# A change to a kernel

A Trainium2 kernel in raw Bass. Each change is traced through the code before it is run; then its result is given, and at the end why.

## The inputs

The reference program's inputs, by name, type and shape:

~~~text
L0_attn_x: float32 [16, 1024, 256]
L0_attn_q_w: float32 [256, 256]
L0_attn_q_b: float32 [256]
L0_attn_k_w: float32 [256, 256]
L0_attn_k_b: float32 [256]
L0_attn_v_w: float32 [256, 256]
L0_attn_v_b: float32 [256]
L0_attn_o_w: float32 [256, 256]
L0_attn_o_b: float32 [256]
L0_ffn_w_gate: float32 [704, 256]
L0_ffn_w_up: float32 [704, 256]
L0_ffn_w_down: float32 [256, 704]
L0_c: float32 [16, 256]
L0_wmod: float32 [256, 1536]
~~~

## The kernel

This version passes the check below. Parts that the changes do not touch are left out, as marked.

~~~python
import math
from contextlib import ExitStack
import concourse.bass as bass
from concourse import mybir
ALU = mybir.AluOpType
ACT = mybir.ActivationFunctionType
AX = mybir.AxisListType
F32 = mybir.dt.float32
BF16 = mybir.dt.bfloat16
I32 = mybir.dt.int32
U32 = mybir.dt.uint32
P = 128
BANK = 512
B, S, D = 16, 1024, 256
H, HD = 16, 16
G = 4
NG = H // G
T = S // P
C = D // P
FF = 704
FH = FF // 2
GU = 2 * FF // P
FC = -(-FF // P)
BLOCK = 16
EPS = 1e-5
SPLIT = 6 * HD
KS = SPLIT + 6
KT = KS + 3
Q_PARTS = (0, 0, 0, 1, 1, 2)
K_PARTS = (0, 1, 2, 0, 1, 0)
VW = HD + 1
MASKED = -3.0e38
MAGIC = 1.5 * 2.0 ** 22
BELOW = 1.0 - 2.0 ** -24
RSQRT_GUESS = float(0x5F3759DF)
UNITS = (("q", 0), ("k", 0), ("q", 1), ("k", 1))
PART_SLOT = (0, 1, 2, 0)
P_SLOTS = 3
NPAIR = T // 2
JOBS = NPAIR + T
STEPS = [(kt, c) for kt in range(T) for c in range(2) if c == 1 or kt < T // 2]
NS = len(STEPS)
DIAGONAL = [s for s, (kt, c) in enumerate(STEPS) if c == kt // (T // 2)]
def span(s):
    kt, c = STEPS[s]
    q0 = max(kt * P, c * BANK)
    return q0, (c + 1) * BANK - q0
class Plan:
    SPAN = 215.0
    RINGS = {"A": ("PE", "ACT"), "D": ("PE", "DVE"), "Q": ("DVE", "POOL")}
    def __init__(self):
        self.jobs, self.order = {}, {e: [] for e in ("PE", "ACT", "DVE", "POOL", "SP")}
    def add(self, engine, event, cost, due, *after, lag=0.06, ring=None, takes=None, lock=None):
        self.jobs[engine, event] = (cost, due, [a for a in after if a], lag, ring, takes, lock)
    def settle(self):
        done, free = {}, {e: 0.0 for e in self.order}
        filled = {r: [] for r in self.RINGS}
        emptied = {r: 0 for r in self.RINGS}
        gone = {r: [] for r in self.RINGS}
        held = None
        left = dict(self.jobs)
        while left:
            best = None
            for key, (cost, due, after, lag, ring, takes, lock) in left.items():
                if any(a in left for a in after):
                    continue
                t = max([free[key[0]]] + [done[a] for a in after if a in done])
                if ring:
                    n = len(filled[ring])
                    if n - emptied[ring] >= 2:
                        continue
                    if n >= 2:
                        t = max(t, gone[ring][n - 2])
                    if ring == "A" and held is not None and (lock is None or lock[0] != held):
                        continue
                if takes and filled[takes][emptied[takes]:emptied[takes] + 1] != [key[1]]:
                    continue
                rank = (max(t, free[key[0]] + 0.05), due)
                if best is None or rank < best[0]:
                    best = (rank, key, t)
            assert best, sorted(left)[:20]
            _, key, t = best
            cost, due, after, lag, ring, takes, lock = left.pop(key)
            engine, event = key
            free[engine] = t + cost
            done[key] = t + cost + lag
            self.order[engine].append(event)
            if ring:
                filled[ring].append(event)
                if lock:
                    held = None if lock[1] else lock[0]
            if takes:
                emptied[takes] += 1
                gone[takes].append(done[key])
        self.length = max(free.values())
        self.rings = filled
        return self
def plan(here, prev, nxt):
    p = Plan()
    L = p.SPAN
    def pe(event, cost, due, *after, ring, on, takes_cost, then=(), lock=None):
        p.add("PE", event, cost, due, *after, lag=0.22, ring=ring, lock=lock)
        p.add(on, event, takes_cost, due, ("PE", event), *then, takes=ring)
    def follow(name, *event):
        return (name, event) if (name, event) in p.jobs else None
    if prev:
# ... lines 107 to 150 left out
        last, n = None, 0
# ... lines 152 to 178 left out
                pe(("TR", c, hf), 0.45, 0.08 * L + c, ("DVE", ("N3", 0)), ("DVE", ("N3", 1)), ("PE", ("O", NPAIR - 1)) if prev else None,
                   ring="A", on="ACT", takes_cost=0.8)
        last = None
        for u in range(4):
            for hf in range(2):
                due = (0.12 + 0.12 * u) * L
                pe(("U", u, hf), 1.73, due, ("ACT", ("TR", 0, hf)), ("ACT", ("TR", 1, hf)), last, ring="A", on="ACT", takes_cost=0.7,
                   then=(("POOL", ("SPL", u - 2)),) if u >= 2 else ())
                last = ("PE", ("U", u, hf))
            p.add("POOL", ("SPL", u), 6.4, due, ("ACT", ("U", u, 0)), ("ACT", ("U", u, 1)), ("POOL", ("SPL", u - 1)) if u else None,
                  *((("SP", ("MOVE", 0, g)) for g in (0, 1)) if u == 3 else ()))
        for u, g in ((0, 0), (1, 0), (0, 1), (1, 1), (2, 2), (3, 2), (2, 3), (3, 3)):
            p.add("SP", ("MOVE", u, g), 3.9, (g + 1) * L / NG, ("POOL", ("SPL", u)),
                  ("PE", ("T", g, NS - 1, G - 1)) if here else None,
                  ("SP", ("TOP", g + 1)) if here and g + 1 < NG else None, lag=6.0)
        for v in range(2):
            pe(("V", v), 3.45, L, ("ACT", ("TR", 0, 1)), ("ACT", ("TR", 1, 1)), ("ACT", ("T", NG - 1, NS - 1, G - 1)) if here else None,
               ("PE", ("V", 0)) if v else None, ring="D", on="DVE", takes_cost=1.25,
               then=(("PE", ("PV", NG - 1, NS - 1)),) if here else ())
    last, n = None, 0
    for g in range(1 if here else NG, (NG if nxt else NG - 1) + 1):
        for i in range(G):
            for qt in range(T):
                w = (qt + 1) * P
                due = L * n / (NG * G * T) - 8.0 if here else 10.0
                pe(("S", g, i, qt), 0.42e-3 * w + 0.02, due, last, *((("SP", ("MOVE", u, 0)) for u in (0, 1)) if g == NG else ()),
                   ring="D", on="DVE", takes_cost=0.2 + 1.042e-3 * w,
                   then=(("DVE", ("SM", g - 1)),) if (i, qt) == (0, 0) and ("DVE", ("SM", g - 1)) in p.jobs else ())
                last = ("PE", ("S", g, i, qt))
                n += 1
        p.add("DVE", ("SM", g), 1.4, due, ("DVE", ("S", g, G - 1, T - 1)), follow("DVE", "MT", g - 1))
        pe(("MT", g), 0.07, due, ("DVE", ("SM", g)), ring="D", on="DVE", takes_cost=0.25)
        p.add("SP", ("TOP", g), 0.7, due - 30.0, ("DVE", ("MT", g)), lag=4.0)
    return p.settle()
SETUP = ([("CT",)] + [("MM", n) for n in range(3)] + [("MC",)]
         + [("WT", n) for n in range(-(-GU // 2))] + [("WD", m, k) for m in range(C) for k in range(2)])
SETUP_A = [e for e in SETUP if e[0] in ("CT", "MC", "WT", "WD")]
SETUP_D = [e for e in SETUP if e[0] == "MM"]
PLANS = {"start": plan(False, False, True), "first": plan(True, False, True), "each": plan(True, True, True),
         "last": plan(True, True, False), "tail": plan(False, True, False)}
ROUNDS = B - 2
class Ring:
    def __init__(self, name):
        jobs = {s: list(PLANS[s].rings[name]) for s in PLANS}
        jobs["start"] = (SETUP_A if name == "A" else SETUP_D) + jobs["start"]
        self.places = {s: {e: n for n, e in enumerate(jobs[s])} for s in jobs}
        self.bases, n = {}, 0
        for s in jobs:
            self.bases[s] = n
            n += len(jobs[s]) * (ROUNDS if s == "each" else 1)
        assert len(jobs["each"]) % 2 == 0
        self.per = len(jobs["each"])
        self.at("start", 0)
    def at(self, section, i):
        self.place, self.base, self.i = self.places[section], self.bases[section], i if section == "each" else 0
        return self
    def number(self, event):
        return self.base + self.place[event]
    def index(self, event):
        return self.i * self.per + self.number(event)
    def slot(self, event):
        return self.number(event) % 2
STEP_COST = {"O": 2, "LR": 11, "XA": 2, "XR": 3, "XQ": 3, "HR": 3, "HQ": 3, "N1": 2, "N2": 11, "SM": 3, "ON": 1}
class Tally:
    def __init__(self):
        self.n, self.base, self.i, self.each = 0, 0, 0, 0
    def at(self, section, i):
        self.base += self.n + (self.each * (ROUNDS - 1) if section == "last" else 0)
        self.n, self.i = 0, i if section == "each" else 0
        self.each = sum(STEP_COST.get(e[0], 0) for e in PLANS["each"].order["DVE"])
        return self
    def up(self):
        self.n += 1
    def now(self):
        return self.i * self.each + (self.base + self.n)
def hold(eng, passed, sem, value):
    eng.wait_ge(sem, value)
    if not isinstance(value, int):
        eng.sem_inc(passed, 1)
LAST_TURN = {s: [[e for e in PLANS[s].order["ACT"] if e[0] == "TR" and e[2] == hf][-1] for hf in range(2)]
             for s in PLANS if ("TR", 0, 0) in PLANS[s].order["ACT"]}
def adaln_block(nc, x, wq, bq, wk, bk, wv, bv, wo, bo, w_gu, w_down, cond, w_mod, out):
    start_slope = 2.0 ** (-8.0 / H)
    slopes = [start_slope * start_slope ** i for i in range(H)]
    rows_dram = nc.dram_tensor("rows_dram", (B, 4 * D), F32).ap()
    with ExitStack() as ctx:
        def sb(name, shape, dt=F32):
            return ctx.enter_context(nc.sbuf_tensor(name, shape, dt))
        def sem(name):
            return ctx.enter_context(nc.semaphore(name))
        d_ring = ctx.enter_context(nc.psum_tensor("d_ring", [P, 2, 2 * BANK], F32))
        a_ring = ctx.enter_context(nc.psum_tensor("a_ring", [P, 2, BANK], F32))
        o_acc = ctx.enter_context(nc.psum_tensor("o_acc", [P, 2 * BANK], F32))
        qa = [sb(f"qa{g}", [P, G, S], BF16) for g in range(NG)]
        ka = [sb(f"ka{g}", [P, G, S], BF16) for g in range(NG)]
# ... lines 274 to 279 left out
        qk = [xa_flat[:, n * S:(n + 1) * S] for n in range(2)]
        xr = sb("xr", [P, T, D])
        featT = sb("featT", [P, C, S])
        oT = sb("oT", [P, S])
        otok = sb("otok", [P, T, D])
        ga_row = sb("ga_row", [P, D])
        ffn_rows = sb("ffn_rows", [P, 3, D])
        cb_row, sb_row, gb_row = (ffn_rows[:, n, :] for n in range(3))
        obg = sb("obg", [P, D])
        xb = [sb(f"xb{n}", [P, 2 * D]) for n in range(2)]
        xqT = [sb(f"xqT{n}", [P, C, 2 * P]) for n in range(2)]
        hid = [sb(f"hid{n}", [P, FC * P]) for n in range(2)]
        tm = [sb(f"tm{n}", [P, FF]) for n in range(2)]
        hqT = [sb(f"hqT{n}", [P, FC, P]) for n in range(2)]
        delta = [sb(f"delta{n}", [P, D]) for n in range(2)]
        wqT, wkT, wvT, woT, wog = (sb(n, [P, C, D]) for n in ("wqT", "wkT", "wvT", "woT", "wog"))
        wguT = sb("wguT", [P, C, 2 * FF])
        wdT = sb("wdT", [P, FC, D])
        bqc, bkc = sb("bqc", [P, C]), sb("bkc", [P, C])
        bv_row, bo_row = sb("bv_row", [P, D]), sb("bo_row", [P, D])
        modc = sb("modc", [P, 2 * C, B])
        mask = sb("mask", [P, S], BF16)
        maskT = sb("maskT", [P, P], BF16)
        ident, identb = sb("ident", [P, P]), sb("identb", [P, P], BF16)
        stats = sb("stats", [P, T, 6])
        mv, rs = ([sb(f"{n}{k}", shape) for k in range(2)] for n, shape in (("mv", [P, T, 2]), ("rs", [P, T])))
        ve, tn = sb("ve", [P, T]), sb("tn", [P, T])
        top = sb("top", [P, G * T])
        top_rest = sb("top_rest", [P, G * T])
        top_parts = sb("top_parts", [P, 3, G * T], BF16)
        topT = [sb(f"topT{n}", [3 * G * T, P], BF16) for n in range(2)]
        rden = [sb(f"rden{n}", [P, T, G]) for n in range(2)]
        amax, inv = ({k: sb(n + k, [P, w // BLOCK]) for k, w in (("X", 2 * D), ("H", FF))} for n in ("amax", "inv"))
        scales = {k: [sb(f"scale{k}{n}", [P, w // BLOCK]) for n in range(2)] for k, w in (("X", 2 * D), ("H", FF))}
        tiniest = sb("tiniest", [P, FF // BLOCK])
        w_mod_sb = qa[0][:, 0:3, :].rearrange("p a n -> p (a n)").bitcast(F32)
        w_mod_sb2 = qa[1][:, 0:3, :].rearrange("p a n -> p (a n)").bitcast(F32)
        wraw = xr[:, :, :].rearrange("p t f -> p (t f)")
        wraw2 = otok[:, :, :].rearrange("p t f -> p (t f)")
        c_sb = arena[0:B, 0:D]
        csT = arena[:, D:D + C * B].rearrange("p (c n) -> p c n", c=C)
        mod = arena[0:B, 2 * D:8 * D].rearrange("p (a f) -> p a f", a=6)
        gate_abs = arena[0:B, 8 * D:9 * D]
# ... lines 323 to 329 left out
        d_full, d_free = sem("d_full"), sem("d_free")
# ... lines 331 to 345 left out
        sp_passed, act_passed, pool_passed, dve_passed = (sem(n) for n in ("sp_passed", "act_passed", "pool_passed", "dve_passed"))
# ... lines 347 to 351 left out
        mod_ready, static_rows, wq_ready = (sem(n) for n in ("mod_ready", "static_rows", "wq_ready"))
        def d_slot(ring, event):
            return d_ring[:, ring.slot(event), :]
        def a_slot(ring, event):
            return a_ring[:, ring.slot(event), :]
        def quantised(section, p, event):
            jobs = [e for e in PLANS[section].order["DVE"] if e[0] in ("XQ", "HQ")]
            return p * JOBS + (jobs.index(event) + 1)
        def sections(eng, run):
            run("start", None, 0)
            run("first", 0, 0)
            with eng.Fori(0, ROUNDS) as i:
                run("each", i + 1, i)
            run("last", B - 1, 0)
            run("tail", B, 0)
        block = ctx.enter_context(nc.Block())
        @block.sync
        def _(sp):
# ... lines 370 to 382 left out
            for dst, src in ((bv_row, bv), (bo_row, bo)):
                sp.dma_start(dst[:, :], src.broadcast_to((P, D))).then_inc(w_in[2], 16)
            sp.wait_ge(tiny_set, 1)
            sp.dma_start(slope_col[SPLIT:KS, :], slope_row[0:1, 0:6, :]).then_inc(slope_in, 16)
            sp.dma_start(is_a[SPLIT:KS, :], slope_row[0:1, 6, 0:6]).then_inc(slope_in, 16)
            sp.dma_start(is_b[SPLIT:KS, :], slope_row[0:1, 7, 0:6]).then_inc(slope_in, 16)
            sp.wait_ge(mod_ready, 1)
            for n, src in enumerate((2, 4, 3, 5)):
# ... lines 391 to 398 left out
            def batch_tiles(a, b, r):
                return a[bass.ds(b, 1)].rearrange("o (t p) f -> p (o t) f", p=P)[:, 2 * r:2 * r + 2, :]
            def run(section, b, i):
# ... lines 402 to 405 left out
                for e in PLANS[section].order["SP"]:
                    kind = e[0]
                    if kind == "GROW":
                        if section != "first":
                            hold(sp, sp_passed, wog_ready, b)
                        sp.dma_start(ga_row[:, :], rows_dram[bass.ds(b, 1), 0:D].broadcast_to((P, D))).then_inc(ga_in, 16)
                    elif kind == "FROW":
                        if section != "first":
# ... lines 414 to 416 left out
                    elif kind == "XIN":
# ... lines 418 to 420 left out
                        else:
                            sp.wait_ge(a_full, Ring("A").at("start", 0).index(("WD", C - 1, 1)) + 1)
                        sp.dma_start(xr[:, 2 * r:2 * r + 2, :], batch_tiles(x, b, r)).then_inc(xr_in[r], 16)
                    elif kind == "OUT":
# ... lines 425 to 443 left out
                    elif kind == "TOP":
                        g = e[1]
                        hold(sp, sp_passed, d_free, Dr.index(("MT", g)) + 1)
                        sp.dma_start(qa[g % NG][KS:KT, :, :], topT[g % 2][:, :]).then_inc(top_in[g % NG], 16)
            sections(sp, run)
            for r in range(NPAIR):
# ... lines 450 to 452 left out
        def _(pe):
            A, Dr = Ring("A"), Ring("D")
            def open_a(e, *read):
                done = max([A.number(e) - 1] + [A.number(r) + 1 for r in read])
                if done > 0:
                    pe.wait_ge(a_free, A.i * A.per + done)
                return a_slot(A, e)
            def open_d(e):
                if Dr.number(e) >= 2:
                    pe.wait_ge(d_free, Dr.index(e) - 1)
                return d_slot(Dr, e)
            def setup():
                for e in SETUP:
# ... lines 466 to 473 left out
                    elif kind == "MM":
# ... lines 475 to 477 left out
                        for c, w in enumerate((w_mod_sb, w_mod_sb2)):
                            mm = pe.matmul(ps[0:B, 0:BANK], csT[:, c, :], w[:, e[1] * BANK:(e[1] + 1) * BANK],
                                           start=(c == 0), stop=(c == C - 1))
                        mm.then_inc(d_full, 1)
                    elif kind == "MC":
                        ps = open_a(e)
# ... lines 484 to 508 left out
            def run(section, b, i):
# ... lines 510 to 513 left out
                for e in PLANS[section].order["PE"]:
# ... lines 515 to 522 left out
                        mm = pe.matmul(ps[:, 0:w], ka[g][0:KT, h, kt * P:(kt + 1) * P], qa[g][0:KT, h, q0:q0 + w],
                                       start=True, stop=s not in DIAGONAL, skip_group_check=True)
                        if s in DIAGONAL:
                            mm = pe.matmul(ps[:, 0:P], identb[:, :], maskT[:, :], start=False, stop=True,
                                           skip_group_check=True)
                        mm.then_inc(a_full, 1)
                    elif kind == "PV":
                        _, g, s = e
                        kt, c = STEPS[s]
                        q0, w = span(s)
                        if s == 0:
                            if g == 0:
                                pe.wait_ge(va_ready, b + 1)
                            pe.wait_ge(o_free, (b * NG + g) * 2 + 2)
                        pe.wait_ge(a_free, A.index(("T", g, s, G - 1)) + 1)
                        for h in range(G):
                            mm = pe.matmul(o_acc[32 * h:32 * h + VW, q0:q0 + w], va[:, kt, g * G + h, :],
                                           probs[:, s % P_SLOTS, h, 0:w], start=(kt == 0),
                                           stop=(kt == (c + 1) * (T // 2) - 1), skip_group_check=True)
                        mm.then_inc(pv_done, 1)
                    elif kind == "S":
                        _, g, h, qt = e
                        w = (qt + 1) * P
                        ps = open_d(e)
                        if h == 0 and qt == 0:
                            gg = g % NG
                            for u in (2 * (gg // 2), 2 * (gg // 2) + 1):
                                pe.wait_ge(part_in[u, gg], (n if g == NG else b) * 96 + 96)
                        for a in range(0, w, BANK):
                            z = min(w, a + BANK)
                            mm = pe.matmul(ps[:, a:z], qa[g % NG][0:KS, h, qt * P:(qt + 1) * P],
                                           ka[g % NG][0:KS, h, a:z], start=True, stop=True)
                        mm.then_inc(d_full, 1)
                    elif kind == "MT":
                        ps = open_d(e)
                        pe.wait_ge(top_ready, (b * NG + e[1] if section != "start" else 0) + 1)
                        pe.transpose(ps[0:3 * G * T, 0:P // 2].bitcast(BF16),
                                     top_parts[:, :, :].rearrange("p a n -> p (a n)"), identb[:, :]).then_inc(d_full, 1)
                    elif kind == "ON":
                        ps = open_d(e)
                        pe.wait_ge(o_free, ((p if e[1] == NG - 1 else b) * NG + e[1]) * 2 + 4)
                        for t in range(T):
                            mm = pe.transpose(ps[:, t * P:(t + 1) * P], oT[:, t * P:(t + 1) * P], ident[:, :])
                        mm.then_inc(d_full, 1)
                    elif kind == "TR":
                        _, c, hf = e
                        ps = open_a(e)
                        pe.wait_ge(xn_ready, n * 2 + (hf + 1))
                        for t in range(4):
                            mm = pe.transpose(ps[:, t * P:(t + 1) * P], xa[:, 4 * hf + t, c * P:(c + 1) * P], ident[:, :])
                        mm.then_inc(a_full, 1)
                    elif kind == "U":
                        _, u, hf = e
# ... lines 576 to 582 left out
                    elif kind == "V":
                        ps = open_d(e)
                        pe.wait_ge(a_free, A.index(LAST_TURN[section][e[1]]) + 1)
                        for t in range(4):
                            for c in range(C):
                                mm = pe.matmul(ps[:, t * D:(t + 1) * D], featT[:, c, (4 * e[1] + t) * P:(4 * e[1] + t + 1) * P],
                                               wvT[:, c, :], start=(c == 0), stop=(c == C - 1))
                        mm.then_inc(d_full, 1)
                    elif kind == "OT":
                        _, c, hf = e
                        ps = open_a(e)
                        pe.wait_ge(d_free, Dr.index(("ON", NG - 1)) + 1)
                        for t in range(4):
                            mm = pe.transpose(ps[:, t * P:(t + 1) * P], otok[:, 4 * hf + t, c * P:(c + 1) * P], ident[:, :])
                        mm.then_inc(a_full, 1)
                    elif kind == "O":
# ... lines 599 to 603 left out
                        for j in range(2):
                            t = 2 * e[1] + j
                            for c in range(C):
                                mm = pe.matmul(ps[:, j * D:(j + 1) * D], featT[:, c, t * P:(t + 1) * P], wog[:, c, :],
                                               start=(c == 0), stop=(c == C - 1))
                        mm.then_inc(d_full, 1)
                    elif kind == "XT":
                        r = e[1]
# ... lines 612 to 619 left out
                    elif kind in ("GA", "UP"):
# ... lines 621 to 628 left out
                        else:
                            ps = open_d(e)
                            for k in range(2):
                                for c in range(C):
                                    mm = pe.matmul(ps[:, k * BANK:k * BANK + FH], src[:, c, :],
                                                   wguT[:, c, FF + k * FH:FF + (k + 1) * FH],
                                                   start=(c == 0), stop=(c == C - 1))
                            mm.then_inc(d_full, 1)
                    elif kind == "HT":
                        _, t, k = e
# ... lines 639 to 644 left out
                    elif kind == "DN":
# ... lines 646 to 648 left out
                        for c in range(FC):
                            mm = pe.matmul(ps[:, 0:D], hqT[t % 2][:, c, :], wdT[:, c, :], start=(c == 0), stop=(c == FC - 1))
                        mm.then_inc(d_full, 1)
            pe.wait_ge(w_in[2], 16 * 8)
            setup()
            sections(pe, run)
        @block.scalar
        def _(act):
            A, Dr = Ring("A"), Ring("D")
            def setup():
                for e in SETUP_A:
# ... lines 660 to 665 left out
                    elif kind == "MC":
                        for g in range(NG):
                            act.wait_ge(pos_ready, 1)
                            act.wait_ge(ones_set, g + 1)
                            nc.scalar.copy(ka[g][SPLIT:KS, :, :],
                                           pos_a[SPLIT:KS, :].unsqueeze(1).broadcast_to((6, G, S))).then_inc(key_rows, 1)
                        act.wait_ge(a_full, full)
                        nc.scalar.copy(modc[:, :, :], ps[:, 0:2 * C * B].rearrange("p (c n) -> p c n", n=B)).then_inc(a_free, 1)
# ... lines 674 to 689 left out
            def run(section, b, i):
# ... lines 691 to 693 left out
                for e in PLANS[section].order["ACT"]:
                    kind = e[0]
                    if kind == "CO":
                        act.wait_ge(pv_done, (b * NG + (e[1] + 1)) * NS)
                        for c in range(2):
                            nc.scalar.copy(oT[:, c * BANK:(c + 1) * BANK], o_acc[:, c * BANK:(c + 1) * BANK]).then_inc(o_free, 1)
                        continue
                    ps = a_slot(A, e)
# ... lines 702 to 711 left out
                    elif kind == "TR":
# ... lines 713 to 715 left out
                        nc.scalar.activation(featT[:, c, hf * BANK:(hf + 1) * BANK], ps[:, :], ACT.Identity,
                                             bias=modc[:, C + c, at_n], scale=modc[:, c, at_n]).then_inc(a_free, 1)
                    elif kind == "U":
                        _, u, hf = e
# ... lines 720 to 724 left out
                        nc.scalar.activation(qk[u % 2][:, hf * BANK:(hf + 1) * BANK], ps[:, :], ACT.Identity,
                                             bias=bias[:, m:m + 1], scale=factor).then_inc(a_free, 1)
                    elif kind == "OT":
                        _, c, hf = e
                        act.wait_ge(a_full, full)
                        nc.scalar.copy(featT[:, c, hf * BANK:(hf + 1) * BANK], ps[:, :]).then_inc(a_free, 1)
                    elif kind == "XT":
                        act.wait_ge(a_full, full)
# ... lines 733 to 742 left out
                                       ps[:, 0:nch * P].rearrange("p (c n) -> p c n", n=P)).then_inc(a_free, 1)
            act.wait_ge(w_in[0], 48)
            nc.scalar.activation(c_sb[:, :], c_sb[:, :], ACT.Silu).then_inc(cs_ready, 1)
            act.wait_ge(w_in[2], 16 * 8)
            nc.scalar.mul(bqc[:, :], bqc[:, :], 1.0 / math.sqrt(HD)).then_inc(cs_ready, 1)
            act.wait_ge(cs_ready, 2)
            setup()
            act.wait_ge(o_clear, 1)
            act.sem_inc(o_free, 2)
            sections(act, run)
        @block.gpsimd
        def _(pool):
            A, Dr = Ring("A"), Ring("D")
            nc.gpsimd.memset(ident[:, :], 0.0).then_inc(mask_set, 1)
            nc.gpsimd.memset(identb[:, :], 0.0).then_inc(mask_set, 1)
            nc.gpsimd.memset(mask[:, :], 0.0).then_inc(mask_set, 1)
            nc.gpsimd.memset(maskT[:, :], 0.0).then_inc(mask_set, 1)
            pool.wait_ge(mask_set, 4)
            for m in (ident, identb):
                nc.gpsimd.affine_select(out=m[:, :], in_=m[:, :], compare_op=ALU.not_equal, fill=1.0, base=0,
                                        pattern=[[-1, P]], channel_multiplier=1).then_inc(ident_set, 1)
            nc.gpsimd.affine_select(out=mask[:, S - P:S], in_=mask[:, S - P:S], compare_op=ALU.is_ge, fill=MASKED, base=0,
                                    pattern=[[-1, P]], channel_multiplier=1).then_inc(ident_set, 1)
            nc.gpsimd.affine_select(out=maskT[:, :], in_=maskT[:, :], compare_op=ALU.is_ge, fill=MASKED, base=0,
                                    pattern=[[1, P]], channel_multiplier=-1).then_inc(ident_set, 1)
            nc.gpsimd.memset(wdT[:, FC - 1, :], 0.0).then_inc(pool_set, 1)
            for n, (dst, base, pattern) in enumerate(((pos_a, -S // 2, [[P, T], [0, P]]), (pos_b, 0, [[0, T], [1, P]]))):
                pool.wait_ge(pool_set, n + 1)
                nc.gpsimd.iota(dst[SPLIT:KS, :].rearrange("p (t n) -> p t n", t=T), pattern=pattern, base=base,
                               channel_multiplier=0, allow_small_or_imprecise_dtypes=True).then_inc(pool_set, 1)
            pool.wait_ge(pool_set, 3)
            nc.gpsimd.memset(ones[SPLIT:KS, :], 1.0).then_inc(pool_set, 1)
            pool.wait_ge(pool_set, 4)
            for g in range(NG):
                nc.gpsimd.memset(ka[g][SPLIT:KT, :, :], 1.0).then_inc(ones_set, 1)
                pool.wait_ge(ones_set, g + 1)
            for m in range(2):
                nc.gpsimd.memset(hid[m][:, FF:FC * P], 0.0).then_inc(pad_clear, 1)
            def split(u, n):
                dst = parts[PART_SLOT[u]]
                if u == 3:
                    for g in (0, 1):
                        pool.wait_ge(part_in[0, g], n * 96 + 96)
# ... lines 786 to 789 left out
                for hf in range(2):
                    hold(pool, pool_passed, a_free, A.index(("U", u, hf)) + 1)
                nc.gpsimd.tensor_scalar(dst[:, 0, :], qk[u % 2], 1.0, 1.0, ALU.mult, ALU.mult).then_inc(high_done, 1)
                pool.wait_ge(high_done, n * 4 + (u + 1))
                nc.gpsimd.tensor_tensor(qk[u % 2], qk[u % 2], dst[:, 0, :], ALU.subtract).then_inc(rest_done, 1)
                hold(pool, pool_passed, rest_done, n * 4 + (u + 1))
                nc.gpsimd.tensor_scalar(dst[:, 1, :], qk[u % 2], 1.0, 1.0, ALU.mult, ALU.mult).then_inc(mid_done, 1)
                pool.wait_ge(mid_done, n * 4 + (u + 1))
                nc.gpsimd.tensor_tensor(dst[:, 2, :], qk[u % 2], dst[:, 1, :], ALU.subtract).then_inc(split_done, 1)
            def run(section, b, i):
                A.at(section, i)
# ... lines 801 to 803 left out
                for e in PLANS[section].order["POOL"]:
# ... lines 805 to 807 left out
                    elif kind == "OB":
                        pool.wait_ge(ga_in, b * 16 + 16)
                        if section != "first":
                            pool.wait_ge(folded, b * NPAIR)
                        nc.gpsimd.tensor_tensor(obg[:, :], bo_row[:, :], ga_row[:, :], ALU.mult).then_inc(obg_ready, 1)
                    elif kind == "WG":
                        if section != "first":
                            pool.wait_ge(d_full, Dr.index(("O", NPAIR - 1)) + 1)
                        nc.gpsimd.tensor_tensor(wog[:, :, :], woT[:, :, :],
                                                ga_row[:, :].unsqueeze(1).broadcast_to((P, C, D)), ALU.mult).then_inc(wog_ready, 1)
                    elif kind == "FOLD":
                        t = 2 * e[1]
                        pool.wait_ge(obg_ready, b + 1)
                        pool.wait_ge(xr_in[e[1]], b * 16 + 16)
                        nc.gpsimd.tensor_tensor(xr[:, t:t + 2, :], xr[:, t:t + 2, :],
                                                obg[:, :].unsqueeze(1).broadcast_to((P, 2, D)), ALU.add).then_inc(folded, 1)
                    elif kind in ("XQ", "HQ"):
                        done = quantised(section, p, e)
# ... lines 826 to 829 left out
                        pool.wait_ge(rounded, done)
                        nc.gpsimd.tensor_tensor(u, u, m, ALU.subtract).then_inc(gridded, 1)
                        pool.wait_ge(gridded, done)
                        blocks = u.rearrange("p (n k) -> p n k", k=BLOCK)
                        nc.gpsimd.tensor_tensor(blocks, blocks, sc.unsqueeze(2).broadcast_to((P, w // BLOCK, BLOCK)),
                                                ALU.mult).then_inc(quant_done, 1)
                    elif kind == "RES":
                        t = e[1]
                        pool.wait_ge(d_free, Dr.index(("DN", t)) + 1)
                        nc.gpsimd.tensor_tensor(xr[:, t, :], xr[:, t, :], delta[t % 2][:, :], ALU.add).then_inc(x2_done, 1)
            sections(pool, run)
        @block.vector
        def _(dve):
            A, Dr = Ring("A"), Ring("D")
            steps = Tally()
            def step(ins, alone=False):
                ins.then_inc(vector_step, 1)
                steps.up()
                if alone:
                    hold(dve, dve_passed, vector_step, steps.now())
                else:
                    dve.wait_ge(vector_step, steps.now())
            def rsqrt(k):
                var, y = mv[k][:, :, 1], rs[k][:, :]
                v, a = ve[:, :], tn[:, :]
                step(nc.vector.tensor_scalar(v, var, EPS, None, ALU.add))
                step(nc.vector.tensor_scalar(y.bitcast(I32), v.bitcast(I32), -0.5, RSQRT_GUESS, ALU.mult, ALU.add))
                for _ in range(3):
                    step(nc.vector.tensor_tensor(a, y, y, ALU.mult))
                    step(nc.vector.scalar_tensor_tensor(out=a, in0=a, scalar=-0.5, in1=v, op0=ALU.mult, op1=ALU.mult))
                    step(nc.vector.scalar_tensor_tensor(out=y, in0=a, scalar=1.5, in1=y, op0=ALU.add, op1=ALU.mult))
            def moments(k, src, t0, n):
                for t in range(t0, t0 + n):
                    ins = nc.vector.bn_stats(stats[:, t, :], src[:, t, :])
                step(ins, alone=True)
                for t in range(t0, t0 + n):
                    ins = nc.vector.bn_aggr(mv[k][:, t, :], stats[:, t, :])
                step(ins)
            blocks = lambda ap: ap.rearrange("p (n k) -> p n k", k=BLOCK)
            spread = lambda ap: ap.unsqueeze(2).broadcast_to((P, ap.shape[-1], BLOCK))
            def block_scales(src, am, sc, iv):
                step(nc.vector.tensor_reduce(am, blocks(src), AX.X, ALU.max, apply_absolute_value=True))
                step(nc.vector.scalar_tensor_tensor(out=sc, in0=am, scalar=1.0 / 6.0, in1=tiniest[:, 0:am.shape[-1]],
                                                    op0=ALU.mult, op1=ALU.max))
                step(nc.vector.reciprocal(iv, sc))
            def round_to_grid(u, iv, m):
                step(nc.vector.scalar_tensor_tensor(out=blocks(u), in0=blocks(u), scalar=BELOW, in1=spread(iv),
                                                    op0=ALU.mult, op1=ALU.mult))
                step(nc.vector.tensor_scalar(m.bitcast(U32), u.bitcast(U32), 0x7F800000, None, ALU.bitwise_and))
                step(nc.vector.tensor_scalar(m, m, 1.0, MAGIC, ALU.max, ALU.mult))
                return nc.vector.tensor_tensor(u, u, m, ALU.add)
            def quantise(tile, n):
                nb = n // BLOCK
                m, am, sc, iv = tm[0][:, 0:n], amax["H"][:, 0:nb], scales["H"][0][:, 0:nb], inv["H"][:, 0:nb]
                block_scales(tile, am, sc, iv)
                step(round_to_grid(tile, iv, m))
                step(nc.vector.tensor_tensor(tile, tile, m, ALU.subtract))
                return nc.vector.tensor_tensor(blocks(tile), blocks(tile), spread(sc), ALU.mult)
            def run(section, b, i):
                A.at(section, i)
                Dr.at(section, i)
                steps.at(section, i)
                n = b + 1 if section != "start" else 0
                p = b - 1 if section != "start" else None
                for e in PLANS[section].order["DVE"]:
                    kind = e[0]
                    if kind == "S":
                        _, g, h, qt = e
                        w = (qt + 1) * P
                        ps = d_slot(Dr, e)[:, 0:w]
                        hold(dve, dve_passed, d_full, Dr.index(e) + 1)
                        nc.vector.tensor_tensor_reduce(out=ps, in0=ps, in1=mask[:, S - w:S], scale=1.0, scalar=MASKED,
                                                       op0=ALU.add, op1=ALU.max,
                                                       accum_out=top[:, h * T + qt:h * T + qt + 1]).then_inc(d_free, 1)
                    elif kind == "SM":
                        dve.wait_ge(d_free, Dr.index(("S", e[1], G - 1, T - 1)) + 1)
                        step(nc.vector.tensor_scalar(top_parts[:, 0, :], top[:, :], -1.0, None, ALU.mult))
                        step(nc.vector.scalar_tensor_tensor(out=top_rest[:, :], in0=top[:, :], scalar=-1.0, in1=top_parts[:, 0, :],
                                                            op0=ALU.mult, op1=ALU.subtract))
                        step(nc.vector.tensor_copy(top_parts[:, 1, :], top_rest[:, :]))
                        nc.vector.tensor_tensor(top_parts[:, 2, :], top_rest[:, :], top_parts[:, 1, :],
                                                ALU.subtract).then_inc(top_ready, 1)
                    elif kind == "MT":
                        g = e[1]
                        if g >= 2 and section != "start":
                            dve.wait_ge(top_in[g - 2], b * 16 + 16)
                        elif section not in ("start", "first"):
                            dve.wait_ge(top_in[NG - 1], b * 16)
                        dve.wait_ge(d_full, Dr.index(e) + 1)
                        nc.vector.tensor_copy(topT[g % 2][:, :],
                                              d_slot(Dr, e)[0:3 * G * T, 0:P // 2].bitcast(BF16)).then_inc(d_free, 1)
                    elif kind == "ON":
                        g = e[1]
                        o = d_slot(Dr, e).rearrange("p (t h w) -> p t h w", t=T, h=G)
                        dve.wait_ge(d_full, Dr.index(e) + 1)
                        rd = rden[g % 2][:, :, :]
                        step(nc.vector.reciprocal(rd, o[:, :, :, HD]))
                        dst = otok[:, :, g * G * HD:(g + 1) * G * HD].rearrange("p t (h w) -> p t h w", h=G)
                        nc.vector.tensor_tensor(dst, o[:, :, :, 0:HD], rd.unsqueeze(3).broadcast_to((P, T, G, HD)),
                                                ALU.mult).then_inc(d_free, 1)
                    elif kind == "N1":
                        dve.wait_ge(x_in, n * 16 + 16)
# ... lines 932 to 939 left out
                    elif kind == "V":
                        t = 4 * e[1]
                        if section != "start":
                            dve.wait_ge(pv_done, (b * NG + NG) * NS)
                        dve.wait_ge(d_full, Dr.index(e) + 1)
                        ps = d_slot(Dr, e).rearrange("p (t h w) -> p t h w", t=4, h=H)
                        for j in range(4):
                            ins = nc.vector.tensor_tensor(va[:, t + j, :, 0:HD], ps[:, j, :, :],
                                                          bv_row[:, :].rearrange("p (h w) -> p h w", h=H), ALU.add)
                        ins.then_inc(d_free, 1)
                        if e[1] == 1:
                            dve.wait_ge(d_free, Dr.index(e) + 1)
                            dve.sem_inc(va_ready, 1)
                    elif kind == "O":
                        r = e[1]
                        tile = xr[:, 2 * r:2 * r + 2, :]
                        dve.wait_ge(folded, p * NPAIR + (r + 1))
                        dve.wait_ge(d_full, Dr.index(e) + 1)
                        nc.vector.tensor_tensor(tile, d_slot(Dr, e)[:, 0:2 * D].rearrange("p (t f) -> p t f", t=2), tile,
                                                ALU.add).then_inc(d_free, 1)
                        dve.wait_ge(d_free, Dr.index(e) + 1)
                        moments(1, xr, 2 * r, 2)
                    elif kind == "LR":
# ... lines 963 to 980 left out
                    elif kind in ("XR", "HR"):
                        k = kind[0]
                        if kind == "HR":
                            dve.wait_ge(d_free, Dr.index(("UP", e[1])) + 1)
                        block_scales(xb[e[1] % 2][:, :] if k == "X" else hid[e[1] % 2][:, 0:FF],
                                     amax[k][:, :], scales[k][e[1] % 2][:, :], inv[k][:, :])
# ... lines 987 to 992 left out
                    elif kind == "UP":
                        t = e[1]
                        dve.wait_ge(a_free, A.index(("GA", t, 1)) + 1)
                        dve.wait_ge(d_full, Dr.index(e) + 1)
                        halves = lambda ap, w: ap.rearrange("p (k n) -> p k n", n=w)[:, :, 0:FH]
                        h1 = halves(hid[t % 2][:, 0:FF], FH)
                        nc.vector.tensor_tensor(h1, h1, halves(d_slot(Dr, e), BANK), ALU.mult).then_inc(d_free, 1)
                    elif kind == "DN":
                        t = e[1]
                        if t >= 2:
                            dve.wait_ge(x2_done, p * T + (t - 1))
                        dve.wait_ge(d_full, Dr.index(e) + 1)
                        nc.vector.tensor_tensor(delta[t % 2][:, :], d_slot(Dr, e)[:, 0:D], gb_row, ALU.mult).then_inc(d_free, 1)
                assert steps.n == sum(STEP_COST.get(e[0], 0) for e in PLANS[section].order["DVE"])
            for k in range(3):
# ... lines 1008 to 1024 left out
            nc.vector.scalar_tensor_tensor(out=pos_a[SPLIT:KS, :], in0=pos_a[SPLIT:KS, :], scalar=is_a[SPLIT:KS, :],
                                           in1=pos_b[SPLIT:KS, :], op0=ALU.mult, op1=ALU.add).then_inc(pos_ready, 1)
            for n in range(3):
                e = ("MM", n)
                dve.wait_ge(d_full, Dr.index(e) + 1)
                nc.vector.tensor_copy(mod[:, 2 * n:2 * n + 2, :],
                                      d_slot(Dr, e)[0:B, 0:BANK].rearrange("p (a f) -> p a f", a=2)).then_inc(d_free, 1)
# ... lines 1032 to 1062 left out
def f32(v):
    import numpy as np
    return float(np.float32(v))
def bf16(v):
    if v == 0:
        return 0.0
    m, e = math.frexp(v)
    return math.ldexp(round(m * 256), e - 8)
def kernel(**inputs):
# ... lines 1072 to 1074 left out
    def turned(w):
        return np.ascontiguousarray(w.T)
    def by_dim(a):
        return np.ascontiguousarray(a.reshape(a.shape[:-1] + (NG, G, HD)).swapaxes(-1, -2).reshape(a.shape))
    def column(v):
        return np.ascontiguousarray(v.reshape(C, P).T)
# ... lines 1081 to 1092 left out
    args = [nc.dram_tensor(k, v.shape, mybir.dt.from_np(v.dtype), kind="ExternalInput").ap() for k, v in arrays.items()]
    args.append(nc.dram_tensor("out_x", (B, S, D), F32, kind="ExternalOutput").ap())
# ... lines 1095 to 1098 left out
~~~

## The check

Each version is built for the chip and then run in the instruction-level simulator with its race detector on. The run must end, and the outputs must be finite and agree with the reference within bounds. A version can fail by a data race, a semaphore race, a deadlock, NaN or inf, wrong values, a read of memory that it has not written, or a refusal by the build. The simulator fills memory that was never written with NaN and refuses most reads of bytes that still belong to an earlier tile. The race detector takes semaphore waits and drains, with what follows from them, as order. Queue order serves between TensorE's matmuls and transposes, except in the row-tile case below; on another engine it does not order a compute instruction's write after an earlier compute instruction's read, whatever the distance. It also counts as data races, when nothing orders them, two engines on one PSUM bank and 32-partition quadrant, reads included; two matmuls from different row tiles of one tiling mode into one bank and quadrant; and two Pool instructions in which different Q7 cores both read or both write the same 16 partitions, the cores being counted from each operand's start partition. A wait on an engine's compute instruction covers its earlier compute instructions. Most reads of SBUF or PSUM bytes last written under another tensor's name are refused, padding included.

## Change 1, to the kernel above

~~~diff
--- before.py
+++ after.py
@@ -40,7 +40,11 @@
 JOBS = NPAIR + T
 STEPS = [(kt, c) for kt in range(T) for c in range(2) if c == 1 or kt < T // 2]
 NS = len(STEPS)
+TILES = [(0, 0, 4), (1, 0, 4), (2, 0, 2), (2, 2, 2), (3, 0, 2), (3, 2, 2)] + [(qt, h, 1) for qt in range(4, T) for h in range(G)]
+NT = len(TILES)
 DIAGONAL = [s for s, (kt, c) in enumerate(STEPS) if c == kt // (T // 2)]
+def tile_pitch(heads, w):
+    return BANK if heads == 2 else w
 def span(s):
     kt, c = STEPS[s]
     q0 = max(kt * P, c * BANK)
@@ -197,16 +201,15 @@
                then=(("PE", ("PV", NG - 1, NS - 1)),) if here else ())
     last, n = None, 0
     for g in range(1 if here else NG, (NG if nxt else NG - 1) + 1):
-        for i in range(G):
-            for qt in range(T):
-                w = (qt + 1) * P
-                due = L * n / (NG * G * T) - 8.0 if here else 10.0
-                pe(("S", g, i, qt), 0.42e-3 * w + 0.02, due, last, *((("SP", ("MOVE", u, 0)) for u in (0, 1)) if g == NG else ()),
-                   ring="D", on="DVE", takes_cost=0.2 + 1.042e-3 * w,
-                   then=(("DVE", ("SM", g - 1)),) if (i, qt) == (0, 0) and ("DVE", ("SM", g - 1)) in p.jobs else ())
-                last = ("PE", ("S", g, i, qt))
-                n += 1
-        p.add("DVE", ("SM", g), 1.4, due, ("DVE", ("S", g, G - 1, T - 1)), follow("DVE", "MT", g - 1))
+        for j, (qt, _, heads) in enumerate(TILES):
+            w = (qt + 1) * P
+            due = L * n / (NG * sum(h * (q + 1) * P for q, _, h in TILES)) - 8.0 if here else 10.0
+            pe(("S", g, j), heads * (0.42e-3 * w + 0.08), due, last, *((("SP", ("MOVE", u, 0)) for u in (0, 1)) if g == NG else ()),
+               ring="D", on="DVE", takes_cost=0.2 + 1.042e-3 * w * heads,
+               then=(("DVE", ("SM", g - 1)),) if j == 0 and ("DVE", ("SM", g - 1)) in p.jobs else ())
+            last = ("PE", ("S", g, j))
+            n += heads * w
+        p.add("DVE", ("SM", g), 1.4, due, ("DVE", ("S", g, NT - 1)), follow("DVE", "MT", g - 1))
         pe(("MT", g), 0.07, due, ("DVE", ("SM", g)), ring="D", on="DVE", takes_cost=0.25)
         p.add("SP", ("TOP", g), 0.7, due - 30.0, ("DVE", ("MT", g)), lag=4.0)
     return p.settle()
@@ -298,7 +301,7 @@
         bqc, bkc = sb("bqc", [P, C]), sb("bkc", [P, C])
         bv_row, bo_row = sb("bv_row", [P, D]), sb("bo_row", [P, D])
         modc = sb("modc", [P, 2 * C, B])
-        mask = sb("mask", [P, S], BF16)
+        mask = sb("mask", [P, P], BF16)
         maskT = sb("maskT", [P, P], BF16)
         ident, identb = sb("ident", [P, P]), sb("identb", [P, P], BF16)
         stats = sb("stats", [P, T, 6])
@@ -541,17 +544,23 @@
                                            stop=(kt == (c + 1) * (T // 2) - 1), skip_group_check=True)
                         mm.then_inc(pv_done, 1)
                     elif kind == "S":
-                        _, g, h, qt = e
+                        _, g, j = e
+                        qt, h0, heads = TILES[j]
                         w = (qt + 1) * P
                         ps = open_d(e)
-                        if h == 0 and qt == 0:
+                        if j == 0:
                             gg = g % NG
                             for u in (2 * (gg // 2), 2 * (gg // 2) + 1):
                                 pe.wait_ge(part_in[u, gg], (n if g == NG else b) * 96 + 96)
-                        for a in range(0, w, BANK):
-                            z = min(w, a + BANK)
-                            mm = pe.matmul(ps[:, a:z], qa[g % NG][0:KS, h, qt * P:(qt + 1) * P],
-                                           ka[g % NG][0:KS, h, a:z], start=True, stop=True)
+                        for m in range(heads):
+                            for a in range(0, w, BANK):
+                                z = min(w, a + BANK)
+                                at = m * tile_pitch(heads, w) + a
+                                pe.matmul(ps[:, at:at + z - a], qa[g % NG][0:KS, h0 + m, qt * P:(qt + 1) * P],
+                                          ka[g % NG][0:KS, h0 + m, a:z], start=True, stop=z < w, skip_group_check=True)
+                            at = m * tile_pitch(heads, w) + w - P
+                            mm = pe.matmul(ps[:, at:at + P], identb[:, :], mask[:, :],
+                                           start=False, stop=True, skip_group_check=True)
                         mm.then_inc(d_full, 1)
                     elif kind == "MT":
                         ps = open_d(e)
@@ -761,7 +770,7 @@
             for m in (ident, identb):
                 nc.gpsimd.affine_select(out=m[:, :], in_=m[:, :], compare_op=ALU.not_equal, fill=1.0, base=0,
                                         pattern=[[-1, P]], channel_multiplier=1).then_inc(ident_set, 1)
-            nc.gpsimd.affine_select(out=mask[:, S - P:S], in_=mask[:, S - P:S], compare_op=ALU.is_ge, fill=MASKED, base=0,
+            nc.gpsimd.affine_select(out=mask[:, :], in_=mask[:, :], compare_op=ALU.is_ge, fill=MASKED, base=0,
                                     pattern=[[-1, P]], channel_multiplier=1).then_inc(ident_set, 1)
             nc.gpsimd.affine_select(out=maskT[:, :], in_=maskT[:, :], compare_op=ALU.is_ge, fill=MASKED, base=0,
                                     pattern=[[1, P]], channel_multiplier=-1).then_inc(ident_set, 1)
@@ -894,15 +903,18 @@
                 for e in PLANS[section].order["DVE"]:
                     kind = e[0]
                     if kind == "S":
-                        _, g, h, qt = e
+                        _, g, j = e
+                        qt, h0, heads = TILES[j]
                         w = (qt + 1) * P
                         ps = d_slot(Dr, e)[:, 0:w]
-                        hold(dve, dve_passed, d_full, Dr.index(e) + 1)
-                        nc.vector.tensor_tensor_reduce(out=ps, in0=ps, in1=mask[:, S - w:S], scale=1.0, scalar=MASKED,
-                                                       op0=ALU.add, op1=ALU.max,
-                                                       accum_out=top[:, h * T + qt:h * T + qt + 1]).then_inc(d_free, 1)
+                        if heads > 1:
+                            pitch = tile_pitch(heads, w)
+                            ps = d_slot(Dr, e)[:, 0:heads * pitch].rearrange("p (h k) -> p h k", h=heads)[:, :, 0:w]
+                        dve.wait_ge(d_full, Dr.index(e) + 1)
+                        tops = top[:, :].rearrange("p (h t) -> p h t", h=G)[:, h0:h0 + heads, qt]
+                        nc.vector.tensor_reduce(tops, ps, AX.X, ALU.max).then_inc(d_free, 1)
                     elif kind == "SM":
-                        dve.wait_ge(d_free, Dr.index(("S", e[1], G - 1, T - 1)) + 1)
+                        dve.wait_ge(d_free, Dr.index(("S", e[1], NT - 1)) + 1)
                         step(nc.vector.tensor_scalar(top_parts[:, 0, :], top[:, :], -1.0, None, ALU.mult))
                         step(nc.vector.scalar_tensor_tensor(out=top_rest[:, :], in0=top[:, :], scalar=-1.0, in1=top_parts[:, 0, :],
                                                             op0=ALU.mult, op1=ALU.subtract))
~~~

### Trace

1. The diff, hunk by hunk.
- `TILES`, `NT`, `tile_pitch`: 22 S jobs per group instead of 32; pitch `BANK` for two heads, else `w`.
- `plan`: events become `("S", g, j)`; the D ring order and job count change.
- `mask` shrinks to `[P, P]` BF16.
- PE "S": several heads share one `d_ring` slot; score matmuls with `start=True`, then a mask matmul with `start=False`; `d_full` rides on the last mask matmul.
- Pool: `affine_select` covers the whole `mask`.
- DVE "S": `hold` becomes `dve.wait_ge`; `tensor_reduce` from PSUM into a strided `top` view; SM waits on `("S", g, NT-1)`.

2. Coverage of heads and query tiles. qt 0 and 1 take heads 0..3 in one job; qt 2 and 3 take heads (0,1) and (2,3); qt 4..7 take one head each. NT = 6 + 16 = 22. `top` viewed as `[P, 4, 8]` gets column `h*T + qt`, the old index. All 32 columns are written per group before SM reads them.

3. Slot geometry. A slot is 1024 fp32, two banks.
- j=0: w=128, pitch 128, heads at columns 0, 128, 256, 384, all in the slot's first bank.
- j=1: w=256, heads at 0, 256 (first bank) and 512, 768 (second bank); end 1024.
- j=2,3: w=384, pitch 512, columns 0:384 and 512:896.
- j=4,5: w=512, columns 0:512 and 512:1024.
- qt=4: w=640, pieces 0:512 and 512:640, mask at 512:640.
- qt=7: pieces 0:512 and 512:1024, mask at 896:1024.

No matmul output crosses a bank edge or the slot's end.

4. Does a second `start=True` in one bank spoil the first head? The Trainium skill, "PSUM — Partial Sum Buffer", states that a first matmul clears the written-bits of the whole bank on the 32-partition quadrants it writes, but not the data, and that a later matmul without the flag adds where the bit is set. For j=0 the order is score head 0 (start), mask head 0, score head 1 (start), mask head 1, and so on. Each group is finished before the next start in that bank. The mask matmul of head m lands on columns its own score matmul just wrote on all 128 partitions, so it adds. Head 0's data stays readable once its bits are cleared. For qt=4, piece 512:640 starts in the second bank and leaves the first alone; the mask follows on the same columns. The same page states that matmuls start and complete in program order, so `mm.then_inc(d_full, 1)` on the last mask matmul covers the job.

5. The `stop` flags. `stop=z < w` is true for a non-final piece and false for the final one; `stop=True` for the final piece comes with the mask matmul, which covers only its last 128 columns, and all of these matmuls carry `skip_group_check=True`. That page gives the last-matmul flag no effect on hardware. The score operands use partitions 0:102 and `identb` 0:128; both start at partition 0, so no two row tiles meet in a bank.

6. Mask values. `identb.T @ mask` equals `mask`. The select keeps 0 where p − j ≥ 0 and fills −3.0e38 elsewhere, with query on partitions and key on columns, as in the old last block. The off-diagonal terms are 0 × −3e38 = 0. A score plus −3e38 stays within the fp32 range of 3.4e38. Each row keeps its diagonal entry, so the maximum is a true score and the dropped seed `scalar=MASKED` is not needed. `mask`, `identb` are BF16 in SBUF, legal for TensorE.

7. Who orders the writes of `mask` before its new reader, PE? Pool runs `memset(mask)`, waits `mask_set` 4, then four `affine_select` increments of `ident_set`: ident 1, identb 2, mask 3, maskT 4. PE first reads `mask` in section "start", job `("S", 4, 0)`. PE's wait on `ident_set` is in the left-out `setup`. A printed chain also exists: PE waits `part_in[u, gg]` at j == 0; those are the MOVE DMAs, planned after `("POOL", ("SPL", u))`, whose last instruction increments `split_done` and comes after the selects on Pool. A wait on an engine's compute instruction covers its earlier compute instructions. SP's own wait in the MOVE branch is left out. The printed dependencies put the mask write first, with that one link unseen.

8. The reduce operands. Input is one PSUM tensor, `[128, heads, w]`, or `[128, w]` for one head; output `tops` is `[128, heads]` with step 8, or `[128, 1]`. `AX.X` reduces the innermost dimension in both forms. The `0:w` slice skips columns 384:512 and 896:1024 for j=2,3, so no stale column is read. DVE no longer writes the slot.

9. Ring counts. `Ring` takes its places from `PLANS`. In "each", S jobs fall from 128 to 88, a drop of 40, so the parity assert holds. Every S job still gives one `d_full` and one `d_free`. `open_d` waits `d_free >= index − 1`, the DVE read two jobs back. `STEP_COST` has no entry for S and the branch calls no `step`, so the tally assert is unchanged. The plan's left-out lines cannot be checked for old S keys.

10. Does `top` get overwritten while SM still reads it? SM reads `top` in its first two `step` calls, each followed by `dve.wait_ge(vector_step, ...)`. The plan puts job j=0 of group g on DVE after `SM` of g−1. The fourth SM instruction, which has no wait, touches only `top_rest` and `top_parts`. In the other direction, SM waits `d_free >= index(S, g, 21) + 1`; the `last` chain makes j=21 the final S job. Both directions are ordered by printed waits.

11. The removed `hold`. It is `wait_ge` plus `eng.sem_inc(passed, 1)` when the value is not an int, that is inside `Fori`. No printed line waits on `dve_passed`; the other holds also increment only for non-int values, so its count is no usable data signal. The wait on `d_full` itself remains. The likely role is to keep a register-valued wait apart from the next instruction, here a `tensor_tensor_reduce` with `accum_out`; the Trainium skill does not say. The replacing `tensor_reduce` has no accumulator output. In the loop it can now follow a second bare wait left by `step`; the MT, V and UP branches print two bare waits before one instruction, yet what the builder does with such waits before `tensor_reduce` is not decidable from the printed lines.

12. New schedule. Changed costs reorder jobs on PE, DVE and the A ring. Each engine's order comes from one consistent `settle` run that honours all `after` edges and ring depths, so waits mirrored by plan edges form no cycle. Waits not mirrored were examined where printed: DVE "MT" waits `top_in[g-2]`, and TOP of g−2 needs only MT of g−2 plus earlier SP items. PE's wait on `part_in` for g < NG refers to the previous section's moves. Part of the plan is left out.

13. Weighing. No fault follows from the printed lines. The riskiest new access is the `start=False` mask matmul in a bank shared by several heads; it is closed by its position directly after that head's `start=True` matmul, inside `for m in range(heads)`. The remaining possibilities, none certain, are the unseen order of `mask` before PE's read, the dropped `hold`, and an unmirrored wait under the new order. The forecast is a pass.

Verdict before the run: it passes the check (chance of passing: 77 in 100).

### Result

The version passed the check. It also gave the right result on a Trainium2 chip.

## Why change 1 passed

A near version produced NaN or inf:

~~~text
NonfiniteError: dt.float32@a_ring_set+512:[[1024, 128], [1, 512]]_acted has 1 nonfinite elements, 0.00152587890625%
~~~

From that version to this one:

~~~diff
--- before.py
+++ after.py
@@ -559,13 +559,6 @@
                                 pe.matmul(ps[:, at:at + z - a], qa[g % NG][0:KS, h0 + m, qt * P:(qt + 1) * P],
                                           ka[g % NG][0:KS, h0 + m, a:z], start=True, stop=z < w, skip_group_check=True)
-                        per = min(heads, BANK // tile_pitch(heads, w)) if heads > 1 else 1
-                        for m in range(0, heads, per):
                             at = m * tile_pitch(heads, w) + w - P
-                            diagonal = ps[:, at:at + P]
-                            if per > 1:
-                                area = ps[:, m * w:(m + per) * w].rearrange("p (h k) -> p h k", h=per)
-                                diagonal = area[:, :, w - P:w]
-                            mm = pe.matmul(diagonal, identb[:, :],
-                                           mask[:, :].unsqueeze(1).broadcast_to((P, per, P)) if per > 1 else mask[:, :],
+                            mm = pe.matmul(ps[:, at:at + P], identb[:, :], mask[:, :],
                                            start=False, stop=True, skip_group_check=True)
                         mm.then_inc(d_full, 1)
~~~

Several heads now share a PSUM bank: j=0 puts four heads at columns 0, 128, 256, 384, and j=1 puts two in each bank. The rule comes from the Trainium skill, "PSUM — Partial Sum Buffer": a first matmul clears the written-bits of its whole bank on the 32-partition quadrants it writes, and a later matmul without that flag adds where a bit is set and overwrites where it is clear.

Here `pe.matmul(ps[:, at:at + P], identb[:, :], mask[:, :], start=False, ...)` stands inside `for m in range(heads)`, straight after that head's `start=True` matmul, so the mask is added before the next head clears the bank.

The near version issued the mask in a second loop, `for m in range(0, heads, per)`, after all scores. `per` is 4 for j=0 and 2 for j=1. Heads 0 to 2 at qt 0, and heads 0 and 2 at qt 1, had lost their bits, so the mask replaced their diagonal scores. For heads 0 to 2, `top` at qt 0 became 0 instead of the row maximum. That offset reaches `qa[g % NG][KS:KT, :, :]` through TOP and the `[0:KT]` matmul into `a_ring`.

The message names an activation result from `a_ring_set+512`, slot 1, with 1 of 128 × 512 = 65536 elements nonfinite. That is likely the exponential overflowing on a wrongly shifted score; those ACT lines are left out.

The trace in hindsight. The forecast was right. Step 4 decided it: it followed the written-bits head by head in the shared bank and closed the risk by the mask matmul's place in the loop, which step 13 named as the riskiest access. Step 7 rested on left-out lines (PE's wait in `setup`, SP's MOVE wait), step 11 on a guess about the purpose of `hold`, steps 9 and 12 on unseen parts of `plan`. The pass settles these for the check: `mask` is ordered before PE's read, the bare `dve.wait_ge` builds and runs, and the new order does not deadlock. The right result on the chip was a separate run.

To carry over. When a change packs several accumulation groups into one PSUM bank and 32-partition quadrant, list the matmuls of that bank and quadrant in issue order and check that no other group's `start=True` there falls between a group's own `start=True` and its `start=False` matmul; otherwise that matmul overwrites instead of adding.
